# A change to a kernel

A Trainium2 kernel in raw Bass. Each change is traced through the code before it is run; then its result is given, and at the end why.

## The inputs

The reference program's inputs, by name, type and shape:

~~~text
x: float32 [6250, 256]
src: int32 [100000]
dst: int32 [100000]
edge_weight: float32 [100000]
L0_gnn_W_weight: float32 [256, 256]
L0_gnn_W_bias: float32 [256]
L0_ffn_W_ih: float32 [1024, 256]
L0_ffn_W_hh: float32 [1024, 256]
L0_ffn_b_ih: float32 [1024]
L0_ffn_b_hh: float32 [1024]
L0_ffn_W_lin: float32 [2, 256]
L0_ffn_b_lin: float32 [2]
L0_ffn_fw_att: float32 [1, 256]
L0_ffn_bw_att: float32 [1, 256]
~~~

## The kernel

This version passes the check below.

~~~python
from contextlib import ExitStack
import concourse.bass as bass
from concourse import mybir
N, D, E = 6250, 256, 100000
P = 128
G4 = 4 * D
EP, EC = 125, 800
NB = -(-N // P)
LASTB = N - (NB - 1) * P
TILES = (E + NB * (P - 1)) // P + 1
TU = 10
TILES = -(-TILES // TU) * TU
SEGS, SEGL = 125, 50
WARM = 74
SU = 16
CH = 160
NCH = EC // CH
XPR = WARM + N + WARM + SEGL
TOL = 2.0 ** -19
EPS = 1e-5
CLOSED = -1.0e4
def build(nc, A, out, slow_sweeps=SEGS - 1, tol=TOL):
    f32, i32, u8 = mybir.dt.float32, mybir.dt.int32, mybir.dt.uint8
    u32 = mybir.dt.uint32
    bf16 = mybir.dt.bfloat16
    ALU = mybir.AluOpType
    ACT = mybir.ActivationFunctionType
    AX = mybir.AxisListType
    ds = bass.ds
    RMAX = bass.bass_isa.ReduceOp.max
    sup_d = nc.dram_tensor("support_scratch", [NB * P, D], f32).ap()
    rec_d = nc.dram_tensor("record_scratch", [P * TILES, 3], f32).ap()
    xp_d = nc.dram_tensor("gate_input_scratch", [XPR, G4], f32).ap()
    x1_d = nc.dram_tensor("x1_scratch", [NB * P, D], f32).ap()
    with ExitStack() as ctx:
        def sb(name, shape, dt=f32):
            return ctx.enter_context(nc.sbuf_tensor(name, shape, dt))
        def pb(name, shape, dt=f32):
            return ctx.enter_context(nc.psum_tensor(name, shape, dt))
        def sem(name):
            return ctx.enter_context(nc.semaphore(name))
        big_a = sb("big_a", [P, NB + 1, D])
        big_b = sb("big_b", [P, NB + 1, D])
        big_c = sb("big_c", [P, NB + 1, D])
        consts = sb("consts_sb", [P, 5, P])
        ident, iota, before, shift, ones = (consts[:, i, :] for i in range(5))
        w_gnn = sb("w_gnn", [P, 2, D])
        b_gnn = sb("b_gnn", [P, D])
        w_ih = sb("w_ih", [P, 2, G4])
        b_ih = sb("b_ih_sb", [P, G4])
        b_hh = sb("b_hh_sb", [P, G4])
        w_lin = sb("w_lin", [P, 2, D])
        b_lin = sb("b_lin", [P, 2])
        fw = sb("fw", [P, D])
        bw = sb("bw", [P, D])
        records = sb("records", [P, TILES, 3])
        recs = records[:].rearrange("p t k -> p (t k)")[0:EP, 0:EC * 3].rearrange("p (c k) -> p c k", k=3)
        rec2 = records[:]
        posf = sb("posf", [EP, EC])
        cum = sb("cum", [EP, CH])
        cnt = sb("cnt", [EP, NB])
        pos0 = sb("pos0", [EP, NB])
        tot = sb("tot", [P, NB])
        tot_i = sb("tot_i", [P, NB], i32)
        tiles_f = sb("tiles_f", [P, NB])
        ends = sb("ends", [P, NB])
        ends_col = sb("ends_col", [NB, 1])
        table = sb("table", [1, TILES], i32)
        stg_i = sb("stg_i", [EP, 2, SU // 2], u32)
        stg_r = sb("stg_r", [EP, 2, SU // 2, 3])
        stg_g = sb("stg_g", [P, 2, TU // 2], u32)
        stg_w = sb("stg_w", [P, 2, TU // 2, 2])
        sums = sb("sums", [P, NB])
        var = sb("var", [P, NB])
        rstd = sb("rstd", [P, NB])
        tmp = sb("tmp", [P, NB])
        xn = sb("xn", [P, 2, D])
        xt = sb("xt", [P, 2, 2, P])
        pr = sb("pr", [P, 2, G4])
        gmax = sb("gmax", [P, 1])
        gall = sb("gall", [P, 1])
        flag = sb("flag", [1, 1], i32)
        spare = big_c[:].rearrange("p b f -> p (b f)")
        taken = {"rank": 0, "gather": 0, "lstm": 0}
        def part(stage, shape, dt=f32):
            size = 1
            for n in shape[1:]:
                size *= n
            at = taken[stage]
            taken[stage] += size
            view = spare[0:shape[0], at:at + size]
            if dt != f32:
                view = view.bitcast(dt)
            if len(shape) == 3:
                view = view.rearrange("p (a b) -> p a b", a=shape[1])
            return view
        src_sb = part("rank", [EP, EC], i32)
        dst_sb = part("rank", [EP, EC], i32)
        bk_i = part("rank", [EP, EC], i32)
        pos_i = part("rank", [EP, EC], i32)
        w_sb = part("rank", [EP, EC])
        bk = part("rank", [EP, EC])
        mask = part("rank", [EP, EC // 4]).bitcast(u8)
        bk_c = part("rank", [EP, CH])
        pos_c = part("rank", [EP, CH])
        mask_c = part("rank", [EP, CH // 4]).bitcast(u8)
        tile_iota = part("rank", [NB, TILES])
        tile_ge = part("rank", [NB, TILES])
        table_f = part("rank", [1, TILES])
        rows = part("gather", [P, TU, D])
        oneh = part("gather", [P, TU, P])
        w_hh = part("lstm", [P, 2, G4])
        xp = part("lstm", [SEGS, 2, G4])
        h_s = part("lstm", [SEGS, 2, D])
        c_s = part("lstm", [SEGS, 2, D])
        start = part("lstm", [SEGS, 2, D])
        gap = part("lstm", [P, 2, D])
        h_t = part("lstm", [P, 2, SEGS])
        act_g, act_i, act_f, act_o, act_c = (part("lstm", [SEGS, D]) for _ in range(5))
        late = records[:].rearrange("p t k -> p (t k)")
        run, diff, base, ig, fc = (late[0:SEGS, i * D:(i + 1) * D] for i in range(5))
        logit = late[0:SEGS, 5 * D:5 * D + 2 * SEGL].rearrange("p (a b) -> p a b", a=2)
        gate = late[0:SEGS, 6 * D:6 * D + SEGL]
        hs = big_a[0:SEGS, 0:SEGL, :]
        x1s = big_b[0:SEGS, 0:SEGL, :]
        wr = big_c[0:SEGS, 0:SEGL, :]
        bank = [pb(f"bank{i}", [P, 512]) for i in range(8)]
        load_w = sem("load_weights")
        load_r = sem("load_recurrent_weights")
        load_c = sem("load_constants")
        load_e = sem("load_edges")
        load_x = sem("load_x")
        zeroed = sem("zeroed")
        rec_zero = sem("records_zeroed")
        v = sem("vector_chain")
        counted = sem("edges_counted")
        prefixed = sem("counts_prefixed")
        ends_r = sem("bucket_ends_ready")
        ends_t = sem("ends_transposed")
        ge_done = sem("tile_compare_done")
        table_s = sem("tile_blocks_summed")
        table_r = sem("tile_table_ready")
        placed = sem("edges_placed")
        staged = sem("scatter_staged")
        scat = [sem(f"scattered{i}") for i in range(2)]
        go = sem("gpsimd_may_issue")
        dgo = sem("vector_may_loop")
        rec_l = sem("records_loaded")
        gst = sem("gather_staged")
        gat = [sem(f"gathered{i}") for i in range(TU)]
        oh_r = sem("onehot_ready")
        prod = sem("tile_product_done")
        added = sem("tile_added")
        var_r = sem("variance_ready")
        sq = sem("sqrt_done")
        cdone = sem("rows_centred")
        xn_r = sem("normalised_ready")
        xt_p = sem("transposed_in_psum")
        xt_r = sem("transposed_ready")
        pj = sem("projected")
        pr_r = sem("projection_copied")
        st0 = [sem(f"projection_stored{i}") for i in range(2)]
        xn_r2 = sem("normalised2_ready")
        xt_p2 = sem("transposed2_in_psum")
        xt_r2 = sem("transposed2_ready")
        pj2 = sem("projected2")
        pr_r2 = sem("projection2_copied")
        st2 = [sem(f"projection2_stored{i}") for i in range(2)]
        x1_r = sem("x1_ready")
        x1_st = sem("x1_stored")
        x1_ld = sem("x1_by_segment_loaded")
        pad_r = sem("pad_rows_ready")
        pad_s = sem("pad_rows_stored")
        xp_l = [sem(f"gate_input_loaded{i}") for i in range(2)]
        inj = sem("gate_input_in_psum")
        gi_r = sem("gates_gi_ready")
        f_r = sem("gate_f_ready")
        o_r = sem("gate_o_ready")
        a_gi = sem("act_gi_done")
        a_f = sem("act_f_done")
        a_o = sem("act_o_done")
        a_c = sem("tanh_c_done")
        s_m = sem("state_products_done")
        s_c = sem("c_ready")
        s_h = sem("h_ready")
        t_p = sem("h_transposed_in_psum")
        t_r = sem("h_transposed_ready")
        kept = sem("h_kept")
        shf = sem("state_shifted")
        gapd = sem("gap_measured")
        gapa = sem("gap_over_all")
        flg = sem("flag_ready")
        shs = sem("shift_copied")
        fin = sem("lstm_finished")
        segt = sem("segment_totals_ready")
        segp = sem("segment_prefix_done")
        res = sem("result_ready")
        out_s = sem("result_stored")
        block = ctx.enter_context(nc.Block())
        STEPS = WARM + SEGL
        TSLOW = STEPS + slow_sweeps * SEGL
        @block.sync
        def _(sp):
            sp.dma_start(src_sb, A["src"].rearrange("(p c) -> p c", p=EP)).then_inc(load_e, 16)
            sp.dma_start(dst_sb, A["dst"].rearrange("(p c) -> p c", p=EP)).then_inc(load_e, 16)
            sp.dma_start(w_sb, A["edge_weight"].rearrange("(p c) -> p c", p=EP)).then_inc(load_e, 16)
            sp.dma_start(consts[:], A["consts"].rearrange("k p f -> p k f")).then_inc(load_c, 16)
            sp.dma_start(tile_iota, A["tile_iota"].partition_broadcast(NB)).then_inc(load_c, 16)
            sp.wait_ge(zeroed, 1)
            sp.dma_start(big_a[:, 0:NB - 1, :], A["x"][0:(NB - 1) * P, :].rearrange("(b p) f -> p b f", p=P)
                         ).then_inc(load_x, 16)
            sp.dma_start(big_a[0:LASTB, NB - 1, :], A["x"][(NB - 1) * P:N, :]).then_inc(load_x, 16)
            sp.wait_ge(zeroed, 2)
            sp.dma_start(rec_d.rearrange("(p t) k -> p (t k)", p=P),
                         rec2.rearrange("p t k -> p (t k)")).then_inc(rec_zero, 16)
            for k, (name, tile) in enumerate([("w_gnn", w_gnn), ("w_ih", w_ih)]):
                sp.dma_start(tile[:], A[name].rearrange("(k p) f -> p k f", p=P)).then_inc(load_w, 16)
            sp.dma_start(b_gnn[:], A["b_gnn"].partition_broadcast(P)).then_inc(load_w, 16)
            sp.dma_start(b_ih[:], A["b_ih"].partition_broadcast(P)).then_inc(load_w, 16)
            sp.dma_start(b_hh[:], A["b_hh"].partition_broadcast(P)).then_inc(load_w, 16)
            for l in range(2):
                sp.dma_start(w_lin[:, l, :], A["w_lin"][l, :].partition_broadcast(P)).then_inc(load_w, 16)
            sp.dma_start(b_lin[:], A["b_lin"].partition_broadcast(P)).then_inc(load_w, 16)
            sp.dma_start(fw[:], A["fw"].partition_broadcast(P)).then_inc(load_w, 16)
            sp.dma_start(bw[:], A["bw"].partition_broadcast(P)).then_inc(load_w, 16)
            def store_support(t, q, nth):
                first = sp.snap(t * P) if not isinstance(t, int) else t * P
                sp.wait_ge(pr_r, t + 1)
                sp.dma_start(sup_d[ds(first, P), :], pr[:, q, 0:D]).then_inc(st0[q], 16)
            with sp.Fori(0, NB // 2) as it:
                store_support(it * 2, 0, it)
                store_support(it * 2 + 1, 1, it)
            store_support(NB - 1, 0, NB // 2)
            for q in range(2):
                sp.wait_ge(scat[q], 16 * EC // 2)
            sp.dma_start(rec2.rearrange("p t k -> p (t k)"),
                         rec_d.rearrange("(p t) k -> p (t k)", p=P)).then_inc(rec_l, 16)
            sp.wait_ge(pad_r, 1)
            sp.dma_start(xp_d[0:WARM, :], pr[0:WARM, 0, :]).then_inc(pad_s, 16)
            sp.wait_ge(x1_r, 1)
            sp.dma_start(x1_d.rearrange("(b p) f -> p b f", p=P), big_b[:, 0:NB, :]).then_inc(x1_st, 16)
            def store_gate_input(t, q):
                first = sp.snap(t * P + WARM) if not isinstance(t, int) else t * P + WARM
                sp.wait_ge(pr_r2, t + 1)
                sp.dma_start(xp_d[ds(first, P), :], pr[:, q, :]).then_inc(st2[q], 16)
            sp.wait_ge(pad_s, 16)
            with sp.Fori(0, NB // 2) as it:
                store_gate_input(it * 2, 0)
                store_gate_input(it * 2 + 1, 1)
            store_gate_input(NB - 1, 0)
            sp.wait_ge(pr_r2, NB)
            sp.dma_start(w_hh, A["w_hh"].rearrange("(k p) f -> p k f", p=P)).then_inc(load_r, 16)
            sp.wait_ge(st2[0], 16 * (NB // 2 + 1))
            sp.wait_ge(st2[1], 16 * (NB // 2))
            sp.wait_ge(x1_st, 16)
            sp.dma_start(x1s, x1_d[0:N, :].rearrange("(k l) f -> k l f", l=SEGL)).then_inc(x1_ld, 16)
            def load_gate_input(u, t, q, first=False):
                row = t if isinstance(t, int) else sp.snap(t)
                if not first:
                    sp.wait_ge(inj, u - 1)
                sp.dma_start(xp[:, q, :], xp_d[ds(row, SEGS, step=SEGL), :]).then_inc(xp_l[q], 16)
            load_gate_input(0, 0, 0, True)
            load_gate_input(1, 1, 1, True)
            with sp.Fori(1, STEPS // 2) as it:
                load_gate_input(it * 2, it * 2, 0)
                load_gate_input(it * 2 + 1, it * 2 + 1, 1)
            sp.wait_ge(flg, 1)
            ok = sp.value_load(flag[0:1, 0:1], min_val=0, max_val=1)
            with sp.If(ok == 0):
                with sp.Fori(0, slow_sweeps) as sweep:
                    with sp.Fori(0, SEGL // 2) as it:
                        for q in range(2):
                            load_gate_input(sweep * SEGL + it * 2 + (STEPS + q), it * 2 + (WARM + q), q)
            sp.wait_ge(res, 1)
            sp.dma_start(out.rearrange("(k l) f -> k l f", l=SEGL), wr).then_inc(out_s, 16)
            sp.wait_ge(out_s, 16)
        @block.gpsimd
        def _(pool):
            nc.gpsimd.memset(big_a[:, NB - 1, :], 0.0).then_inc(zeroed, 1)
            nc.gpsimd.memset(rec2, 0.0).then_inc(zeroed, 1)
            nc.gpsimd.memset(big_b[:], 0.0).then_inc(zeroed, 1)
            pool.wait_ge(rec_zero, 16)
            HU = SU // 2
            with pool.Fori(0, EC // SU) as it:
                for q in range(2):
                    pool.wait_ge(staged, it * 2 + (q + 1))
                    pool.sem_inc(go, 1)
                    for j in range(HU):
                        pool.indirect_dma_start(
                            out=rec_d, out_offset=bass.IndirectOffsetOnAxis(ap=stg_i[:, q, j:j + 1], axis=0),
                            in_=stg_r[:, q, j, :], in_offset=None).then_inc(scat[q], 16)
            GU = TU // 2
            for q in range(2):
                pool.wait_ge(st0[q], 16 * (NB // 2 + 1 - q))
            def gather(it):
                for q in range(2):
                    pool.wait_ge(gst, it * 2 + (q + 1))
                    pool.sem_inc(go, 1)
                    for j in range(GU):
                        s = q * GU + j
                        pool.indirect_dma_start(
                            out=rows[:, s, :], out_offset=None, in_=sup_d,
                            in_offset=bass.IndirectOffsetOnAxis(ap=stg_g[:, q, j:j + 1], axis=0)
                        ).then_inc(gat[s], 16)
            with pool.Fori(0, TILES // TU) as it:
                gather(it)
            pool.wait_ge(s_h, WARM)
            nc.gpsimd.tensor_copy(start[:, 0, :], h_s[:, 1, :])
            nc.gpsimd.tensor_copy(start[:, 1, :], c_s[:, 1, :]).then_inc(kept, 1)
            def keep(u, j, q):
                pool.wait_ge(s_h, u + 1)
                nc.gpsimd.tensor_copy(hs[:, ds(j, 1), :], h_s[:, q:q + 1, :]).then_inc(kept, 1)
            with pool.Fori(0, SEGL // 2) as it:
                for q in range(2):
                    keep(it * 2 + (WARM + q), it * 2 + q, q)
            pool.wait_ge(kept, SEGL + 1)
            pool.wait_ge(gapd, 1)
            nc.gpsimd.partition_all_reduce(gall[:], gmax[:], P, RMAX).then_inc(gapa, 1)
            pool.wait_ge(flg, 1)
            ok = pool.value_load(flag[0:1, 0:1], min_val=0, max_val=1)
            with pool.If(ok == 0):
                with pool.Fori(0, slow_sweeps) as sweep:
                    with pool.Fori(0, SEGL // 2) as it:
                        for q in range(2):
                            keep(sweep * SEGL + it * 2 + (STEPS + q), it * 2 + q, q)
                pool.wait_ge(kept, SEGL * (slow_sweeps + 1) + 1)
            pool.sem_inc(fin, 1)
        @block.scalar
        def _(act):
            HU = SU // 2
            GU = TU // 2
            def stage_scatter(it, q, first=False):
                if not first:
                    act.wait_ge(scat[q], it * (16 * HU))
                nc.scalar.copy(stg_i[:, q, :], posf[:, ds(it * SU + q * HU, HU)])
                nc.scalar.copy(stg_r[:, q, :, :], recs[:, ds(it * SU + q * HU, HU), :]).then_inc(staged, 1)
            def sqrt_var():
                act.wait_ge(var_r, 1)
                nc.scalar.activation(tmp[:], var[:], ACT.Sqrt).then_inc(sq, 1)
            def copy_transposed(t, q, ready, used, out_ready, first=False):
                act.wait_ge(ready, t + 1)
                if not first:
                    act.wait_ge(used, t - 1)
                nc.scalar.copy(xt[:, q, :, :], bank[q][:, 0:2 * P].rearrange("p (k n) -> p k n", k=2)
                               ).then_inc(out_ready, 1)
            act.wait_ge(placed, 1)
            stage_scatter(0, 0, True)
            stage_scatter(0, 1, True)
            sqrt_var()
            copy_transposed(0, 0, xt_p, pj, xt_r, True)
            stage_scatter(1, 0)
            copy_transposed(1, 1, xt_p, pj, xt_r, True)
            stage_scatter(1, 1)
            with act.Fori(2, NB // 2 + 1) as it:
                copy_transposed(it * 2 - 2, 0, xt_p, pj, xt_r)
                stage_scatter(it, 0)
                copy_transposed(it * 2 - 1, 1, xt_p, pj, xt_r)
                stage_scatter(it, 1)
            copy_transposed(NB - 1, 0, xt_p, pj, xt_r)
            with act.Fori(NB // 2 + 1, EC // SU) as it:
                stage_scatter(it, 0)
                stage_scatter(it, 1)
            def stage_gather(it, q, first=False):
                if not first:
                    act.wait_ge(prod, it * TU + (q * GU + GU - TU))
                src = rec2[:, ds(it * TU + q * GU, GU), :]
                nc.scalar.copy(stg_g[:, q, :], src[:, :, 0])
                nc.scalar.copy(stg_w[:, q, :, :], src[:, :, 1:3]).then_inc(gst, 1)
            act.wait_ge(rec_l, 16)
            stage_gather(0, 0, True)
            stage_gather(0, 1, True)
            with act.Fori(1, TILES // TU) as it:
                stage_gather(it, 0)
                stage_gather(it, 1)
            act.wait_ge(var_r, 2)
            nc.scalar.activation(tmp[:], var[:], ACT.Sqrt).then_inc(sq, 1)
            copy_transposed(0, 0, xt_p2, pj2, xt_r2, True)
            copy_transposed(1, 1, xt_p2, pj2, xt_r2, True)
            with act.Fori(1, NB // 2) as it:
                copy_transposed(it * 2, 0, xt_p2, pj2, xt_r2)
                copy_transposed(it * 2 + 1, 1, xt_p2, pj2, xt_r2)
            copy_transposed(NB - 1, 0, xt_p2, pj2, xt_r2)
            def step(u, q):
                act.wait_ge(gi_r, u + 1)
                nc.scalar.activation(act_g, bank[3 * q][0:SEGS, 0:D], ACT.Tanh)
                nc.scalar.activation(act_i, bank[3 * q][0:SEGS, D:2 * D], ACT.Sigmoid).then_inc(a_gi, 1)
                act.wait_ge(f_r, u + 1)
                nc.scalar.activation(act_f, bank[3 * q + 1][0:SEGS, 0:D], ACT.Sigmoid).then_inc(a_f, 1)
                act.wait_ge(o_r, u + 1)
                nc.scalar.activation(act_o, bank[3 * q + 2][0:SEGS, 0:D], ACT.Sigmoid).then_inc(a_o, 1)
                act.wait_ge(s_c, u + 1)
                nc.scalar.activation(act_c, c_s[:, q, :], ACT.Tanh).then_inc(a_c, 1)
            with act.Fori(0, STEPS // 2) as it:
                step(it * 2, 0)
                step(it * 2 + 1, 1)
            act.wait_ge(flg, 1)
            ok = act.value_load(flag[0:1, 0:1], min_val=0, max_val=1)
            with act.If(ok == 0):
                with act.Fori(0, slow_sweeps) as sweep:
                    with act.Fori(0, SEGL // 2) as it:
                        for q in range(2):
                            step(sweep * SEGL + it * 2 + (STEPS + q), q)
        @block.vector
        def _(dve):
            count = [0]
            def link(ins):
                count[0] += 1
                ins.then_inc(v, 1)
                dve.wait_ge(v, count[0])
            V = nc.vector
            dve.wait_ge(load_e, 48)
            V.tensor_scalar(bk_i, src_sb, 7, None, ALU.arith_shift_right)
            link(V.tensor_scalar(pos_i, src_sb, P - 1, None, ALU.bitwise_and))
            dve.wait_ge(rec_zero, 16)
            V.tensor_copy(recs[:, :, 2], pos_i)
            V.tensor_copy(recs[:, :, 1], w_sb)
            V.tensor_copy(recs[:, :, 0], dst_sb)
            link(V.tensor_copy(bk, bk_i))
            dve.wait_ge(load_c, 32)
            with dve.Fori(0, NB) as b:
                V.tensor_scalar(mask, bk, iota[0:EP, ds(b, 1)], None, ALU.is_equal).then_inc(v, 1)
                dve.wait_ge(v, b * 2 + (count[0] + 1))
                V.tensor_reduce(cnt[:, ds(b, 1)], mask, AX.X, ALU.add).then_inc(v, 1)
                dve.wait_ge(v, b * 2 + (count[0] + 2))
            count[0] += 2 * NB
            V.memset(pos_c, 0.0).then_inc(counted, 1)
            dve.wait_ge(prefixed, 1)
            link(V.tensor_copy(tot[:], bank[0][:, 0:NB]))
            link(V.tensor_scalar(tot_i[:], tot[:], float(P - 1), None, ALU.add))
            link(V.tensor_scalar(tot_i[:], tot_i[:], 7, None, ALU.arith_shift_right))
            link(V.tensor_copy(tiles_f[:], tot_i[:]))
            link(V.tensor_tensor_scan(ends[:], tiles_f[:], tiles_f[:], 0.0, ALU.add, ALU.bypass))
            link(V.tensor_tensor(tmp[:], ends[:], tiles_f[:], ALU.subtract))
            link(V.tensor_scalar(tmp[:], tmp[:], float(P), -1.0, ALU.mult, ALU.add))
            V.tensor_tensor(pos0[:], tmp[0:EP, :], bank[1][0:EP, 0:NB], ALU.add).then_inc(ends_r, 1)
            dve.wait_ge(ends_r, 1)
            each = 4 * NB + 2
            with dve.Fori(0, NCH) as c:
                V.tensor_scalar(bk_c, bk[:, ds(c * CH, CH)], 0.0, None, ALU.add).then_inc(v, 1)
                dve.wait_ge(v, c * each + (count[0] + 1))
                dve.sem_inc(dgo, 1)
                with dve.Fori(0, NB) as b:
                    n = c * each + b * 4 + (count[0] + 1)
                    V.tensor_scalar(mask_c, bk_c, iota[0:EP, ds(b, 1)], None, ALU.is_equal).then_inc(v, 1)
                    dve.wait_ge(v, n + 1)
                    V.tensor_tensor_scan(cum[:], mask_c, mask_c, pos0[:, ds(b, 1)], ALU.add, ALU.bypass).then_inc(v, 1)
                    dve.wait_ge(v, n + 2)
                    V.tensor_scalar(pos0[:, ds(b, 1)], cum[:, CH - 1:CH], 0.0, None, ALU.add).then_inc(v, 1)
                    V.copy_predicated(pos_c, mask_c, cum[:]).then_inc(v, 1)
                    dve.wait_ge(v, n + 4)
                V.tensor_scalar(posf[:, ds(c * CH, CH)], pos_c, 0.0, None, ALU.add).then_inc(v, 1)
                dve.wait_ge(v, c * each + (count[0] + each))
            count[0] += each * NCH
            link(V.tensor_copy(pos_i, posf[:]))
            V.tensor_scalar(bk_i, pos_i, 7, None, ALU.arith_shift_right)
            link(V.tensor_scalar(pos_i, pos_i, P - 1, None, ALU.bitwise_and))
            link(V.tensor_copy(bk, bk_i))
            V.scalar_tensor_tensor(posf[:], pos_i, float(TILES), bk, ALU.mult, ALU.add).then_inc(placed, 1)
            dve.wait_ge(ends_t, 1)
            link(V.tensor_copy(ends_col[:], bank[2][0:NB, 0:1]))
            V.tensor_scalar(tile_ge, tile_iota, ends_col[:, 0:1], None, ALU.is_ge).then_inc(ge_done, 1)
            dve.wait_ge(table_s, 1)
            V.tensor_scalar(table_f[0:1, 0:512], bank[3][0:1, 0:512], float(NB - 1), float(D), ALU.min, ALU.mult)
            link(V.tensor_scalar(table_f[0:1, 512:TILES], bank[4][0:1, 0:TILES - 512], float(NB - 1), float(D),
                                 ALU.min, ALU.mult))
            link(V.tensor_copy(table[:], table_f))
            def norm(rowsin, nth):
                link(V.tensor_reduce(sums[:], rowsin, AX.X, ALU.add))
                link(V.tensor_scalar(sums[:], sums[:], 1.0 / D, None, ALU.mult))
                link(V.tensor_tensor(big_c[:, 0:NB, :], rowsin,
                                     sums[:].rearrange("p (b o) -> p b o", o=1).broadcast_to([P, NB, D]), ALU.subtract))
                squares = pr[:].rearrange("p a (b f) -> p (a b) f", f=D)
                with dve.Fori(0, NB // 8) as b:
                    n = b * 2 + count[0]
                    part_c = big_c[:, ds(b * 8, 8), :]
                    V.tensor_tensor(squares, part_c, part_c, ALU.mult).then_inc(v, 1)
                    dve.wait_ge(v, n + 1)
                    V.tensor_reduce(sums[:, ds(b * 8, 8)], squares, AX.X, ALU.add).then_inc(v, 1)
                    dve.wait_ge(v, n + 2)
                count[0] += NB // 8 * 2
                link(V.tensor_tensor(squares[:, 0, :], big_c[:, NB - 1, :], big_c[:, NB - 1, :], ALU.mult))
                link(V.tensor_reduce(sums[:, NB - 1:NB], squares[:, 0, :], AX.X, ALU.add))
                V.tensor_scalar(var[:], sums[:], 1.0 / D, EPS, ALU.mult, ALU.add).then_inc(var_r, 1)
                dve.wait_ge(sq, nth)
                link(V.reciprocal(rstd[:], tmp[:]))
                link(V.tensor_tensor(tmp[:], rstd[:], rstd[:], ALU.mult))
                link(V.tensor_tensor(tmp[:], tmp[:], var[:], ALU.mult))
                link(V.tensor_scalar(tmp[:], tmp[:], -0.5, 1.5, ALU.mult, ALU.add))
                link(V.tensor_tensor(rstd[:], rstd[:], tmp[:], ALU.mult))
            def normalise(t, q, ready, free, first=False):
                if not first:
                    dve.wait_ge(free, t - 1)
                V.tensor_scalar(xn[:, q:q + 1, :], big_c[:, ds(t, 1), :], rstd[:, ds(t, 1)], None,
                                ALU.mult).then_inc(ready, 1)
            def evacuate_support(t, q, first=False):
                dve.wait_ge(pj, t + 1)
                if not first:
                    dve.wait_ge(st0[q], t * 8 - q * 8)
                V.tensor_tensor(pr[:, q, 0:D], bank[2 + q][:, 0:D], b_gnn[:], ALU.add).then_inc(pr_r, 1)
            dve.wait_ge(load_x, 32)
            dve.wait_ge(zeroed, 1)
            norm(big_a[:, 0:NB, :], 1)
            dve.wait_ge(load_w, 16 * 10)
            V.tensor_tensor(b_ih[:], b_ih[:], b_hh[:], ALU.add)
            normalise(0, 0, xn_r, xt_p, True)
            normalise(1, 1, xn_r, xt_p, True)
            evacuate_support(0, 0, True)
            normalise(2, 0, xn_r, xt_p)
            evacuate_support(1, 1, True)
            normalise(3, 1, xn_r, xt_p)
            with dve.Fori(1, NB // 2 - 1) as it:
                evacuate_support(it * 2, 0)
                normalise(it * 2 + 2, 0, xn_r, xt_p)
                evacuate_support(it * 2 + 1, 1)
                normalise(it * 2 + 3, 1, xn_r, xt_p)
            evacuate_support(NB - 3, 0)
            normalise(NB - 1, 0, xn_r, xt_p)
            evacuate_support(NB - 2, 1)
            evacuate_support(NB - 1, 0)
            dve.wait_ge(st0[0], 16 * (NB // 2 + 1))
            dve.wait_ge(st0[1], 16 * (NB // 2))
            link(V.memset(pr[:], 0.0))
            V.memset(pr[0:WARM, 0, D:2 * D], CLOSED)
            V.memset(pr[0:WARM, 0, 3 * D:4 * D], CLOSED).then_inc(pad_r, 1)
            GU = TU // 2
            regs = [dve.alloc_register(f"tile_block{s}") for s in range(TU)]
            acc = big_b[:].rearrange("p b f -> p (b f)")
            def onehots(it, q):
                dve.wait_ge(gst, it * 2 + q + 1)
                for j in range(GU):
                    s = q * GU + j
                    V.tensor_scalar(oneh[:, s, :], iota[:], stg_w[:, q, j, 1:2], stg_w[:, q, j, 0:1],
                                    ALU.is_equal, ALU.mult).then_inc(oh_r, 1)
            def add_tiles(it, q, vals):
                for j in range(GU):
                    s = q * GU + j
                    dve.wait_ge(prod, it * TU + (s + 1))
                    at = acc[:, ds(vals[s], D)]
                    V.tensor_tensor(at, at, bank[s % 2][:, 0:D], ALU.add).then_inc(added, 1)
                    dve.wait_ge(added, it * TU + (s + 1))
            dve.wait_ge(zeroed, 3)
            onehots(0, 0)
            def blocks(it):
                dve.reg_load(regs, table[0:1, ds(it * TU, TU)])
                return [dve.snap(r, min_val=0, max_val=(NB - 1) * D) for r in regs]
            with dve.Fori(0, TILES // TU - 1) as it:
                vals = blocks(it)
                onehots(it, 1)
                add_tiles(it, 0, vals)
                onehots(it + 1, 0)
                add_tiles(it, 1, vals)
            last = TILES // TU - 1
            vals = blocks(last)
            onehots(last, 1)
            add_tiles(last, 0, vals)
            add_tiles(last, 1, vals)
            dve.wait_ge(pad_s, 16)
            V.tensor_tensor(big_b[:, 0:NB, :], big_b[:, 0:NB, :], big_a[:, 0:NB, :], ALU.add).then_inc(x1_r, 1)
            dve.wait_ge(x1_r, 1)
            norm(big_b[:, 0:NB, :], 2)
            def evacuate_gates(t, q, first=False):
                dve.wait_ge(pj2, t + 1)
                if not first:
                    dve.wait_ge(st2[q], t * 8 - q * 8)
                for c in range(2):
                    last = V.tensor_tensor(pr[:, q, c * 512:c * 512 + 512], bank[2 + 2 * q + c][:],
                                           b_ih[:, c * 512:c * 512 + 512], ALU.add)
                last.then_inc(pr_r2, 1)
            dve.wait_ge(pad_s, 16)
            normalise(0, 0, xn_r2, xt_p2, True)
            normalise(1, 1, xn_r2, xt_p2, True)
            evacuate_gates(0, 0, True)
            normalise(2, 0, xn_r2, xt_p2)
            evacuate_gates(1, 1, True)
            normalise(3, 1, xn_r2, xt_p2)
            with dve.Fori(1, NB // 2 - 1) as it:
                evacuate_gates(it * 2, 0)
                normalise(it * 2 + 2, 0, xn_r2, xt_p2)
                evacuate_gates(it * 2 + 1, 1)
                normalise(it * 2 + 3, 1, xn_r2, xt_p2)
            evacuate_gates(NB - 3, 0)
            normalise(NB - 1, 0, xn_r2, xt_p2)
            evacuate_gates(NB - 2, 1)
            evacuate_gates(NB - 1, 0)
            V.memset(gap, 0.0)
            V.memset(c_s, 0.0).then_inc(s_m, 1)
            V.memset(h_t, 0.0).then_inc(t_r, 1)
            dve.wait_ge(s_m, 1)
            def step(u, q, extra, own=None):
                dve.wait_ge(a_gi, u + 1)
                V.tensor_tensor(ig, act_g, act_i, ALU.mult).then_inc(s_m, 1)
                dve.wait_ge(a_f, u + 1)
                V.tensor_tensor(fc, act_f, c_s[:, 1 - q, :], ALU.mult).then_inc(s_m, 1)
                if own is not None:
                    dve.wait_ge(kept, own)
                dve.wait_ge(s_m, u * 2 + 3)
                V.tensor_tensor(c_s[:, q, :], ig, fc, ALU.add).then_inc(s_c, 1)
                dve.wait_ge(a_c, u + 1)
                V.tensor_tensor(h_s[:, q, :], act_o, act_c, ALU.mult).then_inc(s_h, 1)
                copy_h(u + extra)
            def copy_h(n):
                dve.wait_ge(t_p, n + 1)
                V.tensor_copy(h_t, bank[6][:, 0:2 * P].rearrange("p (k n) -> p k n", k=2)[:, :, 0:SEGS]
                              ).then_inc(t_r, 1)
            with dve.Fori(0, WARM // 2) as it:
                step(it * 2, 0, 0)
                step(it * 2 + 1, 1, 0)
            with dve.Fori(0, SEGL // 2) as it:
                for q in range(2):
                    step(it * 2 + (WARM + q), q, 0, it * 2 + 1)
            dve.wait_ge(shf, 1)
            dve.wait_ge(kept, 1)
            for k in range(2):
                ins = V.tensor_tensor(gap[0:SEGS, k, :], bank[7][0:SEGS, k * D:(k + 1) * D], start[:, k, :],
                                      ALU.subtract)
            link(ins)
            V.tensor_reduce(gmax[:], gap, AX.XY, ALU.max, apply_absolute_value=True).then_inc(gapd, 1)
            dve.wait_ge(gapa, 1)
            V.tensor_scalar(flag[:], gall[0:1, :], tol, None, ALU.is_le).then_inc(flg, 1)
            dve.wait_ge(flg, 1)
            ok = dve.value_load(flag[0:1, 0:1], min_val=0, max_val=1)
            with dve.If(ok == 0):
                with dve.Fori(0, slow_sweeps) as sweep:
                    dve.wait_ge(shf, sweep + 1)
                    dve.wait_ge(kept, sweep * SEGL + (SEGL + 1))
                    V.tensor_copy(h_s[:, 1, :], bank[7][0:SEGS, 0:D])
                    V.tensor_copy(c_s[:, 1, :], bank[7][0:SEGS, D:2 * D]).then_inc(shs, 1)
                    dve.wait_ge(shs, sweep + 1)
                    copy_h(sweep * (SEGL + 1) + STEPS)
                    dve.sem_inc(dgo, 1)
                    with dve.Fori(0, SEGL // 2) as it:
                        for q in range(2):
                            step(sweep * SEGL + it * 2 + (STEPS + q), q, sweep + 1,
                                 sweep * SEGL + it * 2 + (SEGL + q))
            dve.wait_ge(fin, 1)
            for l in range(2):
                link(V.tensor_tensor(wr, hs, w_lin[0:SEGS, l:l + 1, :].broadcast_to([SEGS, SEGL, D]), ALU.mult))
                link(V.tensor_reduce(logit[:, l, :], wr, AX.X, ALU.add))
            link(V.tensor_scalar(logit[:, 0, :], logit[:, 0, :], b_lin[0:SEGS, 0:1], None, ALU.add))
            link(V.scalar_tensor_tensor(gate, logit[:, 1, :], b_lin[0:SEGS, 1:2], logit[:, 0, :],
                                        ALU.add, ALU.is_gt))
            link(V.tensor_tensor(wr, hs, gate.rearrange("k (l o) -> k l o", o=1).broadcast_to([SEGS, SEGL, D]),
                                 ALU.mult))
            V.tensor_reduce(run, wr.rearrange("k l f -> k f l"), AX.X, ALU.add).then_inc(segt, 1)
            V.tensor_tensor(diff, fw[0:SEGS, :], bw[0:SEGS, :], ALU.subtract)
            dve.wait_ge(segp, 1)
            link(V.tensor_tensor(base, bank[6][0:SEGS, D:2 * D], bw[0:SEGS, :], ALU.mult))
            link(V.tensor_tensor(run, bank[6][0:SEGS, 0:D], diff, ALU.mult))
            link(V.tensor_tensor(run, run, base, ALU.add))
            dve.wait_ge(x1_ld, 16)
            with dve.Fori(0, SEGL) as j:
                n = j * 4 + count[0]
                V.tensor_tensor(ig, wr[:, ds(j, 1), :].rearrange("k l f -> k (l f)"), diff, ALU.mult).then_inc(v, 1)
                V.scalar_tensor_tensor(fc, hs[:, ds(j, 1), :].rearrange("k l f -> k (l f)"), 2.0,
                                       x1s[:, ds(j, 1), :].rearrange("k l f -> k (l f)"), ALU.mult, ALU.add)
                V.tensor_tensor(base, wr[:, ds(j, 1), :].rearrange("k l f -> k (l f)"), fw[0:SEGS, :], ALU.mult
                                ).then_inc(v, 1)
                dve.wait_ge(v, n + 2)
                V.tensor_tensor(run, run, ig, ALU.add)
                V.tensor_tensor(fc, fc, base, ALU.subtract).then_inc(v, 1)
                dve.wait_ge(v, n + 3)
                V.tensor_tensor(wr[:, ds(j, 1), :].rearrange("k l f -> k (l f)"), fc, run, ALU.add).then_inc(v, 1)
                dve.wait_ge(v, n + 4)
            count[0] += 4 * SEGL
            V.memset(run[0:1, 0:1], 0.0).then_inc(res, 1)
        @block.tensor
        def _(pe):
            mm = nc.tensor.matmul
            pe.wait_ge(load_c, 32)
            pe.wait_ge(counted, 1)
            mm(bank[1][0:EP, 0:NB], before[0:EP, 0:EP], cnt[:], start=True, stop=True)
            mm(bank[0][:, 0:NB], ones[0:EP, :], cnt[:], start=True, stop=True).then_inc(prefixed, 1)
            pe.wait_ge(ends_r, 1)
            mm(bank[2][0:NB, 0:1], ends[0:1, :], ones[0:1, 0:1], start=True, stop=True).then_inc(ends_t, 1)
            pe.wait_ge(ge_done, 1)
            mm(bank[3][0:1, 0:512], ones[0:NB, 0:1], tile_ge[:, 0:512], start=True, stop=True)
            mm(bank[4][0:1, 0:TILES - 512], ones[0:NB, 0:1], tile_ge[:, 512:TILES], start=True, stop=True
               ).then_inc(table_s, 1)
            def transpose_rows(t, q, ready, copied, done, first=False):
                pe.wait_ge(ready, t + 1)
                if not first:
                    pe.wait_ge(copied, t - 1)
                for k in range(2):
                    ins = nc.tensor.transpose(bank[q][:, k * P:(k + 1) * P], xn[:, q, k * P:(k + 1) * P], ident[:])
                ins.then_inc(done, 1)
            def project_support(t, q, first=False):
                pe.wait_ge(xt_r, t + 1)
                if not first:
                    pe.wait_ge(pr_r, t - 1)
                for k in range(2):
                    ins = mm(bank[2 + q][:, 0:D], xt[:, q, k, :], w_gnn[:, k, :], start=k == 0, stop=k == 1)
                ins.then_inc(pj, 1)
            def project_gates(t, q, first=False):
                pe.wait_ge(xt_r2, t + 1)
                if not first:
                    pe.wait_ge(pr_r2, t - 1)
                for c in range(2):
                    for k in range(2):
                        ins = mm(bank[2 + 2 * q + c][:], xt[:, q, k, :], w_ih[:, k, c * 512:(c + 1) * 512],
                                 start=k == 0, stop=k == 1)
                ins.then_inc(pj2, 1)
            def all_blocks(project, ready, copied, done):
                transpose_rows(0, 0, ready, copied, done, True)
                transpose_rows(1, 1, ready, copied, done, True)
                project(0, 0, True)
                transpose_rows(2, 0, ready, copied, done)
                project(1, 1, True)
                transpose_rows(3, 1, ready, copied, done)
                with pe.Fori(1, NB // 2 - 1) as it:
                    project(it * 2, 0)
                    transpose_rows(it * 2 + 2, 0, ready, copied, done)
                    project(it * 2 + 1, 1)
                    transpose_rows(it * 2 + 3, 1, ready, copied, done)
                project(NB - 3, 0)
                transpose_rows(NB - 1, 0, ready, copied, done)
                project(NB - 2, 1)
                project(NB - 1, 0)
            pe.wait_ge(load_w, 16 * 10)
            all_blocks(project_support, xn_r, xt_r, xt_p)
            def tile_products(it, first=False):
                for s in range(TU):
                    pe.wait_ge(oh_r, it * TU + (s + 1))
                    pe.wait_ge(gat[s], it * 16 + 16)
                    if not (first and s < 2):
                        pe.wait_ge(added, it * TU + (s - 1))
                    mm(bank[s % 2][:, 0:D], oneh[:, s, :], rows[:, s, :], start=True, stop=True).then_inc(prod, 1)
            tile_products(0, True)
            with pe.Fori(1, TILES // TU) as it:
                tile_products(it)
            all_blocks(project_gates, xn_r2, xt_r2, xt_p2)
            PARTS = ((0, 0, 2 * D, gi_r), (1, 2 * D, D, f_r), (2, 3 * D, D, o_r))
            def inject(u, nth, q, first=False):
                pe.wait_ge(xp_l[q], nth * 16 + 16)
                if not first:
                    pe.wait_ge(a_o, u - 1)
                for c, at, width, _ in PARTS:
                    ins = mm(bank[3 * q + c][0:SEGS, 0:width], ident[0:SEGS, 0:SEGS], xp[:, q, at:at + width],
                             start=True, stop=False)
                ins.then_inc(inj, 1)
            def recur(u, q, extra):
                pe.wait_ge(t_r, u + extra + 1)
                for c, at, width, ready in PARTS:
                    for k in range(2):
                        ins = mm(bank[3 * q + c][0:SEGS, 0:width], h_t[:, k, :], w_hh[:, k, at:at + width],
                                 start=False, stop=k == 1)
                    ins.then_inc(ready, 1)
            def transpose_h(q):
                for k in range(2):
                    ins = nc.tensor.transpose(bank[6][:, k * P:k * P + SEGS], h_s[:, q, k * P:(k + 1) * P],
                                              ident[0:SEGS, 0:SEGS])
                ins.then_inc(t_p, 1)
            def shift_state():
                for k, state in enumerate((h_s, c_s)):
                    ins = mm(bank[7][0:SEGS, k * D:(k + 1) * D], shift[0:SEGS, 0:SEGS], state[:, 1, :],
                             start=True, stop=True)
                ins.then_inc(shf, 1)
            def pair(u, nth, extra, last=False):
                for q in range(2):
                    recur(u + q, q, extra)
                    if not (last and q):
                        inject(u + (q + 1), nth + q, 1 - q)
                    pe.wait_ge(s_h, u + (q + 1))
                    transpose_h(q)
            pe.wait_ge(pr_r2, NB)
            pe.wait_ge(load_r, 16)
            inject(0, 0, 0, True)
            recur(0, 0, 0)
            inject(1, 0, 1, True)
            pe.wait_ge(s_h, 1)
            transpose_h(0)
            recur(1, 1, 0)
            inject(2, 1, 0)
            pe.wait_ge(s_h, 2)
            transpose_h(1)
            with pe.Fori(1, STEPS // 2 - 1) as it:
                pair(it * 2, it, 0)
            pair(STEPS - 2, STEPS // 2 - 1, 0, True)
            shift_state()
            pe.wait_ge(flg, 1)
            ok = pe.value_load(flag[0:1, 0:1], min_val=0, max_val=1)
            with pe.If(ok == 0):
                with pe.Fori(0, slow_sweeps) as sweep:
                    pe.wait_ge(shs, sweep + 1)
                    transpose_h(1)
                    first = sweep * SEGL + STEPS
                    nth = sweep * (SEGL // 2) + STEPS // 2
                    inject(first, nth, 0)
                    with pe.Fori(0, SEGL // 2 - 1) as it:
                        pair(sweep * SEGL + it * 2 + STEPS, sweep * (SEGL // 2) + it + STEPS // 2, sweep + 1)
                    pair(sweep * SEGL + (STEPS + SEGL - 2), sweep * (SEGL // 2) + (STEPS // 2 + SEGL // 2 - 1),
                         sweep + 1, True)
                    shift_state()
            pe.wait_ge(segt, 1)
            mm(bank[6][0:SEGS, 0:D], before[0:SEGS, 0:SEGS], run, start=True, stop=True)
            mm(bank[6][0:SEGS, D:2 * D], ones[0:SEGS, 0:SEGS], run, start=True, stop=True).then_inc(segp, 1)
def kernel(**inputs):
    import numpy as np
    import concourse.bacc as bacc
    from concourse.bass_utils import run_bass_kernel_spmd as run
    def gates_first(a):
        return np.concatenate([a[2 * D:3 * D], a[0:D], a[D:2 * D], a[3 * D:4 * D]], axis=0)
    a = {k: np.asarray(val) for k, val in inputs.items()}
    consts = np.zeros((5, P, P), np.float32)
    consts[0] = np.eye(P)
    consts[1] = np.arange(P)[None, :]
    consts[2] = np.triu(np.ones((P, P)), 1)
    consts[3] = np.eye(P, k=1)
    consts[4] = 1.0
    arrays = {
        "x": a["x"], "src": a["src"], "dst": a["dst"], "edge_weight": a["edge_weight"],
        "w_gnn": a["L0_gnn_W_weight"].T, "b_gnn": a["L0_gnn_W_bias"],
        "w_ih": gates_first(a["L0_ffn_W_ih"]).T, "w_hh": gates_first(a["L0_ffn_W_hh"]).T,
        "b_ih": gates_first(a["L0_ffn_b_ih"]), "b_hh": gates_first(a["L0_ffn_b_hh"]),
        "w_lin": a["L0_ffn_W_lin"], "b_lin": a["L0_ffn_b_lin"],
        "fw": a["L0_ffn_fw_att"].reshape(D), "bw": a["L0_ffn_bw_att"].reshape(D),
        "consts": consts, "tile_iota": np.arange(TILES, dtype=np.float32),
    }
    arrays = {f"in_{k}": np.ascontiguousarray(val) for k, val in arrays.items()}
    nc = bacc.Bacc("TRN2", target_bir_lowering=False, num_devices=1)
    aps = {k[3:]: nc.dram_tensor(k, val.shape, mybir.dt.from_np(val.dtype), kind="ExternalInput").ap()
           for k, val in arrays.items()}
    out = nc.dram_tensor("out", (N, D), mybir.dt.float32, kind="ExternalOutput").ap()
    build(nc, aps, out)
    r = run(nc, [arrays], core_ids=[0])
    return r.results[0]["out"]
~~~

## The check

Each version is built for the chip and then run in the instruction-level simulator with its race detector on. The run must end, and the outputs must be finite and agree with the reference within bounds. A version can fail by a data race, a semaphore race, a deadlock, NaN or inf, wrong values, a read of memory that it has not written, or a refusal by the build. The simulator fills memory that was never written with NaN and refuses most reads of bytes that still belong to an earlier tile.

## Change 1, to the kernel above

~~~diff
--- before.py
+++ after.py
@@ -19,7 +19,7 @@
 TOL = 2.0 ** -19
 EPS = 1e-5
 CLOSED = -1.0e4
-def build(nc, A, out, slow_sweeps=SEGS - 1, tol=TOL):
+def build(nc, A, out, slow_sweeps=SEGS - 1, tol=-1.0):
     f32, i32, u8 = mybir.dt.float32, mybir.dt.int32, mybir.dt.uint8
     u32 = mybir.dt.uint32
     bf16 = mybir.dt.bfloat16
@@ -632,6 +632,8 @@
                         for q in range(2):
                             step(sweep * SEGL + it * 2 + (STEPS + q), q, sweep + 1,
                                  sweep * SEGL + it * 2 + (SEGL + q))
+                dve.wait_ge(shf, slow_sweeps + 1)
+                dve.sem_inc(dgo, 1)
             dve.wait_ge(fin, 1)
             for l in range(2):
                 link(V.tensor_tensor(wr, hs, w_lin[0:SEGS, l:l + 1, :].broadcast_to([SEGS, SEGL, D]), ALU.mult))
~~~

### Trace

1. Hunks.
 - Hunk 1: the default of `build`'s `tol` goes from `2**-19` to `-1.0`. It reaches `V.tensor_scalar(flag[:], gall[0:1, :], tol, None, ALU.is_le)`, hence `flag` and the `If(ok == 0)` on all five engines.
 - Hunk 2: inside the vector engine's `If`, after the sweep loop, `dve.wait_ge(shf, slow_sweeps + 1)` and `dve.sem_inc(dgo, 1)`.

2. Effect of hunk 1. `kernel` calls `build(nc, aps, out)`, so tol = -1. `gmax` is a maximum of absolute values, so `gall >= 0`, `is_le` yields 0, and `flag` = 0. Every engine waits `flg >= 1` before its `value_load`, so all five agree and take the slow path: 124 sweeps of 50 steps, u = 124..6323.

3. Does hunk 2's wait ever end? `shift_state` increments `shf` once after the fast steps and once per sweep: 1 + 124 = 125. The wait asks for 125. PE's last shift needs only `s_h`, which the vector engine raised before this wait. `dgo` is never waited on. No cycle arises here.

4. Gate input loads. Injects 0..123 leave `inj` = 124. Load u=124 waits `inj >= 123`, so inject 122 has freed slot 0. Middle: sweep 1, u=174 waits 173, meaning inject 172 is done. Last: u=6323 waits 6322. `xp_l[0]` had 62 loads; the first slow inject has nth=62 and waits 63*16 = 1008, which load 124 supplies. At the last pair nth = 123*25+62+24 = 3161, wait 50592 = 16*3162, the total. One load per slot is in flight, since load u+2 waits for inject u. Largest DRAM row: 123 + 50*124 = 6323, below XPR = 6448.

5. Transpose handshake. The fast part leaves `t_p` = 124 and `t_r` = 125. In sweep 0 PE waits `shs >= 1` and transposes (`t_p` 125); `copy_h(124)` waits 125 and makes `t_r` 126; `recur(124, 0, 1)` waits 126. Sweep 1: `t_p` is 175 after sweep 0, the new transpose makes 176, and `copy_h(175)` waits 176. The extra term sweep+1 stays in step. Bank 6 is rewritten by PE only after `shs`, which lies behind the previous `copy_h` on the vector queue, a strict FIFO per the Trainium skill's ScalarE/VectorE/TensorE queue notes in "PSUM — Partial Sum Buffer".

6. State products. `s_m` starts at 1 and gains two per step; step 124 waits 251 = 1 + 2*125. Slots: u's parity is q, as 124 and 50 are even. Step 0 of a sweep reads `c_s[:, 1, :]`, just written from bank 7 and covered by `dve.wait_ge(shs, sweep + 1)`.

7. Can `h_s` be overwritten before gpsimd keeps it? `kept` is 51 after the fast part. Sweep start waits sweep*50+51, so the prior sweep is fully kept. Step j waits sweep*50+50+j; keep of j-2 brings the count to exactly 51+50*sweep+j-1, the same number. The final gpsimd wait is 50*125+1 = 6251, and 1+50+6200 = 6251. Then `fin` rises.

8. PSUM. Inject u waits `a_o >= u-1`, so banks 3q..3q+2 were read by the scalar engine two steps earlier. Sweep 1: `inject(174, 87, 0)` needs `a_o >= 173`, met. Its `start=True` and the following `start=False` matmuls are the sole group in each bank. Bank 7 is rewritten at a sweep's end; the vector copies out of it precede `shs`, on which PE waited.

9. End of the slow path. Is anything still reading `big_c` when `wr` is written? `wr` aliases `h_s`, `c_s`, `xp`, `w_hh`. PE's last `shift_state` reads `h_s[:, 1, :]` and `c_s[:, 1, :]`, and neither `fin` nor `s_h` covers it. The new wait for `shf` 125 is exactly that order. PE matmuls complete in program order, so earlier recurrences and injects are covered too. The keep reads end before `fin`, and the last tanh read of `c_s` before `a_c`.

10. Values. `shift` has ones at [k, k+1], so the product moves segment m-1's final state to m and gives segment 0 zeros, matching the closed padding rows (i and o at -1e4 force c = h = 0). After k sweeps segment k is exact, and 124 sweeps cover 125 segments. `gate_input` rows 74+j+50k are the true inputs. Outputs stay finite and close to the reference.

11. Residual doubts: `xp_l` reaching 50592, a ceiling on which the Trainium skill does not say anything, and the run's length with 6200 additional steps, for which no limit is printed.

12. Weighing: no fault was met first on any schedule. The riskiest access is the write of `wr` over the states that PE's final shift reads, closed by `dve.wait_ge(shf, slow_sweeps + 1)`. The forecast is a pass, with a long run or a counter limit as the remaining risk.

Verdict before the run: it passes the check (chance of passing: 79 in 100).

### Result

The version failed with a data race.

~~~text
RaceCondition: Single-core race (core 0)
WRITE(big_c) without proper synchronization with prior op WRITE(big_c) which is DVE instruction #35068, but this WRITE is only synchronized with DVE instructions through #35067.
Prior Instruction I-1575 : DVE TensorCopy wait:S[h_transposed_in_psum]>=R[DVE_tmp_1572] out=[dt.float32@big_c_set+6144:[[12800, 128], [1, 250]]] in=[dt.float32@bank6_set:[[512, 128], [128, 2], [1, 125]]]  update:S[h_transposed_ready]++1
Current Instruction I-1585 : DVE TensorTensor wait:S[lstm_finished]>=1 out=[dt.float32@big_c_set:[[12800, 125], [1, 12800]]] in=[dt.float32@big_a_set:[[12800, 125], [1, 12800]], dt.float32@w_lin_set:[[512, 125], [0, 50], [1, 256]]] op=AluOpType.mult  update:S[vector_chain]++1
~~~

## Trying a fix

The message names two writes of `big_c` by the vector engine. I-1575 is the `tensor_copy` into `h_t` in `copy_h`; it raises `t_r`. I-1585 is the first multiply into `wr`, which covers `h_t`. Synchronisation reaches instruction #35067 only, and the copy is #35068. Hunk 1 sets this off by taking the slow path: its last `copy_h` follows `transpose_h(1)`, while `shift_state` and `fin` do not depend on that copy. On the fast path `link(ins)` follows the last copy and covers it. A repair can wait for the copy's own increment. `t_r` gets 1 from the memset, `STEPS` = 124 from the fast steps and `SEGL + 1` = 51 per sweep: 125 + 124*51 = 6449. Waiting inside the `If` leaves the fast path alone.

~~~diff
--- before.py
+++ after.py
@@ -634,4 +634,5 @@
                                  sweep * SEGL + it * 2 + (SEGL + q))
                 dve.wait_ge(shf, slow_sweeps + 1)
+                dve.wait_ge(t_r, slow_sweeps * (SEGL + 1) + STEPS + 1)
                 dve.sem_inc(dgo, 1)
             dve.wait_ge(fin, 1)
~~~

The new wait asks for 6449, exactly the total of `t_r`, so it ends only when the last copy into `h_t` is done. That copy needs only `t_p`, already raised by the last transpose, so no cycle arises. PE's accesses stay covered by `shf` and the keeps by `fin`. The run had already reached the first write of `wr`; what remains is a fault behind it in the output stage, which the fast path also runs. Chance of passing: 90 in 100.

The patched version passed the check.

The run confirms that the named wait was the missing order: the check passes with the slow path and its 124 sweeps kept. The patch removes the reported race, since the wait holds the first write of `wr` until the last copy has completed. No run of the forced slow path left out the `shf` wait of hunk 2, and the patched version was not run on a chip.

## Why change 1 failed

Program order on the vector engine does not count as completion: a write over bytes that an earlier instruction of the same engine wrote, through an alias or not, needs a wait on that instruction's own increment or on that of a later compute instruction of the same engine, directly or through another engine that waited for it, or an explicit drain of the engine between the two. That program order did not count for these two writes comes from the check's message. Before the change, the awaited gap and flag instructions after the fast steps protected these lines.

On a chip, likely only the checker objects (not run): the Trainium skill calls the vector queue strict FIFO and measured a stale tail of about 32 bf16 columns for a read after a write, while `wr` reaches element 6144 only after 6144 elements.

The trace in hindsight. Step 9 went wrong. It asked only whether anything was still reading `big_c`, listed the aliases as "`h_s`, `c_s`, `xp`, `w_hh`" and looked at readers on other engines. It omitted `h_t`, which the vector engine itself writes. `copy_h` ends every `step`, its `.then_inc(t_r, 1)` is awaited by `recur` alone, and no `recur` follows the last copy: that shows the gap.

Step 5 followed `t_r` only to 126, in sweep 0, and not to its last value. It also leaned on FIFO. Its conclusion on bank 6 stands, because PE waits on `shs`, raised by a later vector instruction.

The kernel before the change has the same gap inside its `If`, but its passing run did not show it. Step 11's doubts are not what the message reports, and the run of the patched version ended with all sweeps in it. Step 12 repeats step 9's gap: the wait on `shf` closes the write of `wr` against PE's shift, but not against the last copy into `h_t`.

To carry over. When a change forces a branch, check that each last write in it, including one by the same engine off the tensor engine, has a completion wait, direct or through another engine, or, for one by the same engine, an explicit drain of it, before the code after the branch reuses its bytes, under the same name or through an alias.
